# A change to a kernel

A Trainium2 kernel in Tile for eight cores. Each change is traced through the code before it is run; then its result is given, and at the end why.

## The inputs

From the reference program:

~~~python
kernel_name = 'mk_vit_tower_cls_d1_tok_img1024_r4_1e375f'
~~~

The reference program's inputs, by name, type and shape, before any split over the cores:

~~~text
x: bfloat16 [8, 512, 256, 4]
cls_tok: bfloat16 [1, 1, 256]
L0_tok_weight: bfloat16 [256, 4]
L0_tok_weighted_sum: bfloat16 [256, 256]
L0_attn_w_qkv: bfloat16 [768, 256]
L0_attn_b_qkv: bfloat16 [768]
L0_attn_w_out: bfloat16 [256, 256]
L0_attn_b_out: bfloat16 [256]
L0_ffn_W_router: bfloat16 [256, 8]
L0_ffn_W_gate: bfloat16 [8, 256, 512]
L0_ffn_b_gate: bfloat16 [8, 512]
L0_ffn_W_up: bfloat16 [8, 256, 512]
L0_ffn_b_up: bfloat16 [8, 512]
L0_ffn_W_out: bfloat16 [8, 512, 256]
L0_ffn_b_out: bfloat16 [8, 256]
~~~

## The kernel

This version passes the check below. Parts that the changes do not touch are left out, as marked.

~~~python
import numpy as np
import ml_dtypes
import concourse.bass as bass
from concourse import mybir
from concourse.libnrt import PhysicalAddress, logical_to_physical_core_id
from concourse.replica_groups import get_dma_mask_from_physical
BF = mybir.dt.bfloat16
F16 = mybir.dt.float16
U16 = mybir.dt.uint16
F32 = mybir.dt.float32
U32 = mybir.dt.uint32
I32 = mybir.dt.int32
ACT = mybir.ActivationFunctionType
OP = mybir.AluOpType
AX = mybir.AxisListType
NTOK = 513
NP = 528
NQ = 544
NG = 65
TT = 88
E = 8
HALVES = [(0, 257), (257, 271)]
NEWTON = 2
PIECES = [(0, 2), (2, 2), (4, 1), (5, 1)]
def input_shard_spec():
    return {"x": (("core_a", "core_b", "hbm"), None, None, None)}
def _consts():
    q = np.arange(128)
    ident = np.eye(128)
    blk = (q[:, None] // 16 == np.arange(8)[None, :]).astype(np.float64)
# ... lines 31 to 38 left out
def _consts16():
    q = np.arange(128)
    rep2 = 2.0 * (q[:, None] % 16 == q[None, :] % 16)
    itok = np.tile(1 + np.arange(NP)[None, :], (128, 1))
    tok = 1 + q[:, None] + TT * np.arange(6)[None, :]
    return np.concatenate([rep2, itok, tok], 1).astype(np.float16)
def kernel(tc, ins, outs):
# ... lines 46 to 52 left out
    with (
        tc.tile_pool(name="sb", bufs=1) as sb,
        tc.tile_pool(name="wk", bufs=2) as wk,
        tc.tile_pool(name="ps", bufs=4, space=bass.MemoryType.PSUM) as ps,
    ):
        def pst(name, tag="m"):
            return ps.tile([128, 512], F32, name=name, tag=tag, bufs=4 if tag == "m" else 2)
        def psb(name, tag="m"):
            return ps.tile([128, 1024], BF, name=name, tag=tag, bufs=4 if tag == "m" else 2)
# ... lines 62 to 88 left out
def _compute(tc, nc, ins, cnp, cdram, cnp16, cdram16, sb, wk, pst, psb, mine):
    pe, dve, act, pool = nc.tensor, nc.vector, nc.scalar, nc.gpsimd
    if True:
# ... lines 92 to 104 left out
        blk = cst[:, 128:136]
# ... lines 106 to 131 left out
        bout = sb.tile([8, 256], BF, name="bout")
# ... lines 133 to 135 left out
        wf = sb.tile([128, E, 4, 256], BF, name="wf")
        c16 = sb.tile([128, cnp16.shape[1]], F16, name="c16")
        nc.sync.dma_start(out=c16[:], in_=cdram16[:, :])
        rep2 = c16[:, 0:128]
        itok = c16[:, 128:128 + NP]
# ... lines 141 to 150 left out
        for _ in range(8):
            pe.matmul(wps[:, :], lhsT=warm[:, 0:128], rhs=warm[:, :], start=True, stop=True, skip_group_check=True)
# ... lines 153 to 172 left out
        o9 = sb.tile([TT, 9], I32, name="o9")
        h1b, hlo, sq2 = [], [], []
        for pi, (t0, nt) in enumerate(PIECES):
            cn = nt * TT
            for nm, lst in (("h1b", h1b), ("hlo", hlo), ("sqb", sq2)):
                lst.append(sb.tile([128, 2, cn + 40], BF, name=f"{nm}{pi}"))
        def pads():
            pool.memset(hnp[:, 0:1, :], 0.0)
            pool.memset(o9[:], 0)
            for pi, (t0, nt) in enumerate(PIECES):
                for lst in (h1b, hlo, sq2):
# ... lines 184 to 187 left out
        for d in range(4):
            dve.tensor_scalar(out=dg[:, 0, d, :], in0=ident, scalar1=wdf[:, 0, d:d + 1], scalar2=None, op0=OP.mult)
            act.mul(dg[:, 1, d, :], ident, wdf[:, 1, d:d + 1])
        wemb = sb.tile([128, 2, 4, 256], BF, name="wemb", tag="wemb")
        for oc in range(2):
            for ic in range(2):
                p = pst("wembp")
                pe.matmul(p[:, :], lhsT=ws[:, oc, ic * 128:(ic + 1) * 128], rhs=dg[:, oc].rearrange("p d o -> p (d o)"), start=True, stop=True)
                eng = act.copy if ic == 0 else dve.tensor_copy
                eng(out=wemb[:, ic, :, oc * 128:(oc + 1) * 128], in_=p[:, :].rearrange("p (d o) -> p d o", d=4))
        h32 = sb.tile([128, 2, NP], F32, name="h32")
        h16 = sb.tile([128, 2, NP], BF, name="h16")
        for t in range(4):
            p = psb("xtp")
# ... lines 202 to 206 left out
            eng = act.copy if t % 2 == 1 else dve.tensor_copy
            eng(out=xT[:, :, 1 + t * 128:1 + (t + 1) * 128], in_=p[:, :].rearrange("p (k n) -> p k n", k=8))
        def embed(c0, cn, oc):
            p = pst("hp")
            for k in range(8):
                pe.matmul(p[:, 0:cn], lhsT=wemb[:, k // 4, k % 4, oc * 128:(oc + 1) * 128], rhs=xT[:, k, c0:c0 + cn],
                          start=(k == 0), stop=(k == 7 and c0 > 0), skip_group_check=True)
            if c0 == 0:
                pe.matmul(p[:, 0:1], lhsT=clsr[0:1, oc * 128:(oc + 1) * 128], rhs=onerow[:, 0:1], start=False, stop=True, skip_group_check=True)
            act.copy(out=h16[:, oc, c0:c0 + cn], in_=p[:, 0:cn])
            dve.tensor_copy(out=h32[:, oc, c0:c0 + cn], in_=p[:, 0:cn])
        def ln_var(sq, nt, tag):
            var = pst("var", tag)
            for t in range(nt):
                for oc in range(2):
                    pe.matmul(var[0:TT, t:t + 1], lhsT=sq[:, oc, t * TT:(t + 1) * TT], rhs=ones[:, 0:1], start=(oc == 0), stop=(oc == 1), skip_group_check=True)
            return var
        def ln_rstd(var, nt, rs, y32=None):
            x_ = wk.tile([TT, 6], F32, name="lnx")[:, 0:nt]
            y_ = (wk.tile([TT, 6], F32, name="lny") if y32 is None else y32)[:, 0:nt]
            a_ = wk.tile([TT, 6], F32, name="lna")[:, 0:nt]
            dve.tensor_scalar(out=x_, in0=var[0:TT, 0:nt], scalar1=1e-5, scalar2=None, op0=OP.add)
            yield
            dve.tensor_scalar(out=a_.bitcast(I32), in0=x_.bitcast(I32), scalar1=1, scalar2=None, op0=OP.arith_shift_right)
            yield
            dve.tensor_scalar(out=y_.bitcast(I32), in0=a_.bitcast(I32), scalar1=-1.0, scalar2=float(0x5F3759DF), op0=OP.mult, op1=OP.add)
            yield
            for it in range(NEWTON):
                dve.tensor_tensor(out=a_, in0=y_, in1=y_, op=OP.mult)
                yield
                dve.scalar_tensor_tensor(out=a_, in0=a_, scalar=-0.5, in1=x_, op0=OP.mult, op1=OP.mult)
                yield
                if it == NEWTON - 1:
                    dve.scalar_tensor_tensor(out=rs[:, 0, 0:nt], in0=a_, scalar=1.5, in1=y_, op0=OP.add, op1=OP.mult)
                dve.scalar_tensor_tensor(out=y_, in0=a_, scalar=1.5, in1=y_, op0=OP.add, op1=OP.mult)
                yield
            dve.tensor_tensor(out=rs[:, 1, 0:nt], in0=y_, in1=rs[:, 0, 0:nt], op=OP.subtract)
            yield
        def ln_bcast(rs, t0, nt, tag):
            rb = pst("rb", tag)
            for t in range(nt):
                for k in range(2):
                    pe.matmul(rb[:, t * TT:(t + 1) * TT], lhsT=rs[:, k, t0 + t:t0 + t + 1].to_broadcast([TT, 128]), rhs=ident[0:TT, 0:TT], start=(k == 0), stop=(k == 1), skip_group_check=True)
            return rb[:, 0:nt * TT].unsqueeze(1).to_broadcast([128, 2, nt * TT])
        hc1 = sb.tile([128, 2, NP], F32, name="hc1", tag="hc")
        sq1 = sb.tile([128, 2, NP], BF, name="sq1", tag="sq")
        def mean1(c0, cn):
            mean = pst("mean", "t")
            for oc in range(2):
                pe.matmul(mean[:, 0:cn], lhsT=ones[:], rhs=h16[:, oc, c0:c0 + cn], start=(oc == 0), stop=(oc == 1))
            return mean
        def center1(mean, c0, cn):
            dve.tensor_tensor(out=hc1[:, :, c0:c0 + cn], in0=h32[:, :, c0:c0 + cn], in1=mean[:, 0:cn].unsqueeze(1).to_broadcast([128, 2, cn]), op=OP.subtract)
        def square1(c0, cn):
            act.activation(sq1[:, :, c0:c0 + cn], hc1[:, :, c0:c0 + cn], ACT.Square)
# ... lines 262 to 273 left out
        wpos = {sid: j for j, (sid, _) in enumerate(sets)}
        def windows(a, eng, tag="t"):
            grp = sets[a:a + 4]
            n = len(grp)
            p = psb("wop", tag)
# ... lines 279 to 281 left out
            eng(out=wsh[:, a:a + n, :], in_=p[:, 0:n * 256].rearrange("p (s c) -> p s c", s=n))
# ... lines 283 to 285 left out
        def router_weights():
            p = pst("wrm", "t")
            for kc in range(2):
                pe.matmul(p[:, 0:8], lhsT=nones[:], rhs=wr[:, kc, :], start=(kc == 0), stop=(kc == 1), skip_group_check=True)
            dve.tensor_tensor(out=wrf[:], in0=p[:, 0:8].unsqueeze(1).to_broadcast([128, 2, 8]), in1=wr[:], op=OP.add)
            dve.tensor_copy(out=wrh[:], in_=wrf[:])
            dve.tensor_tensor(out=wrl[:], in0=wrf[:], in1=wrh[:], op=OP.subtract)
# ... lines 293 to 296 left out
        for kc in range(2):
            p = psb("wtp", "t")
            for k in range(6):
                pe.transpose(p[:, k * 128:(k + 1) * 128], wqkv[:, k, kc * 128:(kc + 1) * 128], ident)
            wtp.append(p)
        windows(0, act.copy, "acc")
        var1 = ln_var(sq1, 6, "acc")
        for kc, p in enumerate(wtp):
            act.copy(out=wqT[:, kc, :], in_=p[:, 0:256])
            for dup in range(2):
                act.copy(out=wkT[:, kc, :, dup, :], in_=p[:, 256:512].rearrange("c (g d) -> c g d", d=16))
            act.copy(out=wvT[:, kc].rearrange("c d g -> c g d"), in_=p[:, 512:768].rearrange("c (g d) -> c g d", d=16))
        rs1 = wk.tile([TT, 2, 6], BF, name="lnrs")
# ... lines 310 to 312 left out
        dve.tensor_copy(out=blkf[:], in_=blk)
        lq = sb.tile([8, 4, 32], BF, name="lq")
        dve.tensor_copy(out=lq[:], in_=bq[:].unsqueeze(1).to_broadcast([8, 4, 32]))
        next(lnc)
        lk = sb.tile([16, 8, 16], BF, name="lk")
        dve.tensor_copy(out=lk[:], in_=bkv[:, 0, :].unsqueeze(1).to_broadcast([16, 8, 16]))
        lvt = sb.tile([16, 16], BF, name="lvt")
        p = psb("lvp", "acc")
# ... lines 321 to 324 left out
        dve.tensor_reduce(out=par16[:], in_=d16[0:16, :].rearrange("p (a t) -> p t a", t=2), axis=AX.X, op=OP.add)
        next(lnc)
        lv = sb.tile([16, 4, 2, 16], BF, name="lv")
        for d2 in range(2):
            dve.tensor_scalar(out=lv[:, :, d2, :], in0=lvt[:].unsqueeze(1).to_broadcast([16, 4, 16]), scalar1=par16[:, d2:d2 + 1], scalar2=None, op0=OP.mult)
            next(lnc)
        pair = sb.tile([16, 8], BF, name="pair")
        dve.tensor_tensor(out=pair[:], in0=d16[0:16, 0:16:2], in1=d16[0:16, 1:16:2], op=OP.add)
        next(lnc)
        bT = sb.tile([128, 32], F32, name="bT")
        p = pst("btp", "acc")
        pe.matmul(p[:, 0:8], lhsT=lq[:].rearrange("k a b -> k (a b)"), rhs=ident[0:8, 0:8], start=True, stop=True, skip_group_check=True)
        pe.matmul(p[:, 8:24], lhsT=lk[:].rearrange("k a b -> k (a b)"), rhs=ident[0:16, 0:16], start=True, stop=True, skip_group_check=True)
        pe.matmul(p[:, 24:32], lhsT=lv[:].rearrange("k a b c -> k (a b c)"), rhs=pair[:], start=True, stop=True, skip_group_check=True)
        dve.tensor_copy(out=bT[:], in_=p[:, 0:32])
        windows(4, act.copy, "t")
        for _ in lnc:
            pass
        boT = sb.tile([128, 2], F32, name="boT")
        p = pst("bop", "acc")
        for oc in range(2):
            pe.matmul(p[:, oc:oc + 1], lhsT=bo[0:1, oc * 128:(oc + 1) * 128], rhs=onerow[:, 0:1], start=True, stop=True, skip_group_check=True)
        dve.tensor_copy(out=boT[:], in_=p[:, 0:2])
        bguT = sb.tile([128, 64], F32, name="bguT")
        p = psb("bgp", "acc")
        pe.transpose(p[:, 0:64], bgu[:, :], ident[0:64, 0:64])
        act.copy(out=bguT[:], in_=p[:, 0:64])
        nident = sb.tile([128, 128], BF, name="nident")
        act.mul(nident[:], ident, -1.0)
        for (t0, nt) in ((0, 3), (3, 3)):
            c0, cn = t0 * TT, nt * TT
            rbb = ln_bcast(rs1, t0, nt, "m")
            dve.tensor_tensor(out=hn[:, :, c0:c0 + cn], in0=hc1[:, :, c0:c0 + cn], in1=rbb, op=OP.mult)
        windows(8, act.copy)
        for oc in range(2):
            pool.tensor_scalar(out=h32[:, oc, :], in0=h32[:, oc, :], scalar1=boT[:, oc:oc + 1], scalar2=None, op0=OP.add)
# ... lines 361 to 366 left out
        def qkv(nheads, per, width, boff, wsel, rsel, dst, on_act):
            for i, b0 in enumerate(range(0, nheads, per)):
                nb = min(per, nheads - b0)
                p = pst("qkv")
                n = nb * width
                for hh in range(nb):
                    for kc in range(2):
                        for v in range(4):
                            pe.matmul(p[32 * v:32 * v + 32, hh * width:(hh + 1) * width], lhsT=wsel(kc, b0 + hh), rhs=rsel(kc, v),
                                      start=(kc == 0), stop=(kc == 1), skip_group_check=True, tile_position=(0, 32 * v))
# ... lines 377 to 379 left out
                else:
                    dve.tensor_tensor(out=dst[:, :, b0:b0 + nb].rearrange("p g h -> p h g"), in0=p[:, 0:n].rearrange("p (h i) -> p h i", i=width),
                                      in1=bT[:, boff + b0:boff + b0 + nb].unsqueeze(2).to_broadcast([128, nb, width]), op=OP.add)
        qkv(8, 3, 136, 0, lambda kc, h: wqT[:, kc, 32 * h:32 * h + 32], lambda kc, v: hv[kc][:, :, v, :], qd, (0, 0, 0))
        for k in range(8):
            dve.tensor_scalar(out=qx[:, :, k, :], in0=qd[:], scalar1=blkf[:, k:k + 1], scalar2=None, op0=OP.mult)
# ... lines 386 to 389 left out
        for k in (0,):
            pool.tensor_scalar(out=vx[:, :, k, :], in0=vd[:], scalar1=blkf[:, k:k + 1], scalar2=None, op0=OP.mult)
# ... lines 392 to 394 left out
        st = [{} for _ in blocks]
        def scores(j, half):
            t0, t1 = blocks[j]
            if half == 0:
                st[j].update(s=pst("s"), m=(t1 - t0) * 4, nb=t1 - t0)
            s_ = st[j]["s"]
            for t in (range(t0, t0 + 3) if half == 0 else range(t0 + 3, t1)):
                for b in range(4):
                    for sp in range(2):
                        g = (2 * t + sp) * 4 + b
                        c = ((t - t0) * 4 + b) * 16
                        pe.matmul(s_[64 * sp:64 * sp + 64, c:c + 16], lhsT=qxv[:, g, :], rhs=kd[:, g, :], start=(t == t0 and b == 0), stop=False,
                                  skip_group_check=True, tile_position=(0, 64 * sp))
        def rowmax(j):
            m = st[j]["m"]
            mx = wk.tile([128, 24], BF, name="smx")
            dve.tensor_reduce(out=mx[:, 0:m], in_=st[j]["s"][:, 0:m * 16].rearrange("p (i g) -> p i g", g=16), axis=AX.X, op=OP.max)
            st[j]["mx"] = mx
        def expo(j):
            m, s_ = st[j]["m"], st[j]["s"]
            pe.matmul(s_[:, 0:m * 16].rearrange("p (i g) -> p i g", g=16), lhsT=nident[:], rhs=st[j]["mx"][:, 0:m].unsqueeze(2).to_broadcast([128, m, 16]), start=False, stop=True, skip_group_check=True)
            pex = wk.tile([128, 24, 16], BF, name="pex", bufs=3)
            act.activation(pex[:, 0:m], s_[:, 0:m * 16].rearrange("p (i g) -> p i g", g=16), ACT.Exp, scale=1.0 / 16.0)
            st[j]["pex"] = pex
        def norm(j, eng):
            m, pex = st[j]["m"], st[j]["pex"]
            zs = wk.tile([128, 24], F32, name="zs", bufs=3)
            dve.tensor_reduce(out=zs[:, 0:m], in_=pex[:, 0:m], axis=AX.X, op=OP.add)
            dve.reciprocal(out=zs[:, 0:m], in_=zs[:, 0:m])
            pn = wk.tile([128, 24, 2, 16], BF, name="pn", bufs=3)
            eng.tensor_tensor(out=pn[:, 0:m], in0=pex[:, 0:m].unsqueeze(2).to_broadcast([128, m, 2, 16]), in1=zs[:, 0:m].unsqueeze(2).unsqueeze(3).to_broadcast([128, m, 2, 16]), op=OP.mult)
            st[j]["pn"] = pn
        def transp(j):
            nb, pn = st[j]["nb"], st[j]["pn"]
            tp = psb("tp", "t")
            for t in range(nb):
                pe.transpose(tp[:, t * 128:(t + 1) * 128], pn[:, 4 * t:4 * t + 4].rearrange("p a b c -> p (a b c)"), ident)
            pt = wk.tile([128, 6, 128], BF, name="ptile")
            act.copy(out=pt[:, 0:nb, :], in_=tp[:, 0:nb * 128].rearrange("p (t c) -> p t c", c=128))
            st[j]["pt"] = pt
        def attend(j):
            t0, t1 = blocks[j]
            pt = st[j]["pt"]
            ov = pst("ov", "acc")
            i0, i1 = 4 * t0, min(4 * t1, NG)
            for t in range(t0, t1):
                for k8 in range(8):
# ... lines 442 to 445 left out
                    pe.matmul(ov[64 * s:64 * s + 64, (i - i0) * 16:(i - i0 + 1) * 16], lhsT=vxv[:, kap, :], rhs=pt[:, t - t0, k8 * 16:(k8 + 1) * 16],
                              start=True, stop=True, skip_group_check=True, tile_position=(0, 64 * s))
# ... lines 448 to 453 left out
        def vxd(k):
            dve.tensor_scalar(out=vx[:, :, k, :], in0=vd[:], scalar1=blkf[:, k:k + 1], scalar2=None, op0=OP.mult)
# ... lines 456 to 489 left out
        dve.tensor_scalar(out=oall[:, :, 64], in0=oall[:, :, 64], scalar1=blkf[:, 0:1], scalar2=None, op0=OP.mult)
# ... lines 491 to 495 left out
        rows = [(t0 * TT, nt * TT) for (t0, nt) in PIECES]
        NPC = len(PIECES)
# ... lines 498 to 504 left out
        for h in range(16):
            for par in range(2):
                s = (h + 8 * par) % 16
                base = 32 * h + (h + 8 * par) // 16
                jobs.append((h, par, s, base, 33 if par == 0 else 32))
                if s > 8:
                    jobs.append((h, par, 16 + s, base + 1, 32))
        ys = [None] * NPC
        def yview(pi):
            return ys[pi][:, :].rearrange("p (o n) -> p o n", o=2)[:, :, 0:rows[pi][1]]
        def cols(a, pi):
            c0, cn = rows[pi]
            return a[:, :, c0:c0 + cn]
        def body(a, pi):
            return a[pi][:, :, 0:rows[pi][1]]
        def outproj(pi):
            c0, cn = rows[pi]
            y = ys[pi] = pst("y")
            first = True
            for oc in range(2):
                yo = oc * 256
                for (h, par, sid, r0, nu) in jobs:
                    lo, hi = max(r0, c0), min(r0 + nu, c0 + cn)
                    if lo < hi:
                        a = par + 2 * (lo - r0)
                        n = hi - lo
                        pe.matmul(y[:, yo + lo - c0:yo + hi - c0], lhsT=wsh[:, wpos[sid], oc * 128:(oc + 1) * 128], rhs=oall[:, (h % 2) * 8 + h // 2, a:a + 2 * (n - 1) + 1:2],
                                  start=first, stop=False, skip_group_check=True)
                        first = False
                        yield
                if c0 + cn > NTOK:
                    pe.matmul(y[:, yo + NTOK - c0:yo + cn], lhsT=warm[0:8, 0:128], rhs=warm[0:8, 0:c0 + cn - NTOK], start=False, stop=False, skip_group_check=True)
# ... lines 537 to 539 left out
        def add_out(pi):
            dve.tensor_tensor(out=h1v(pi), in0=yview(pi), in1=cols(h32, pi), op=OP.add)
            act.copy(out=body(h1b, pi), in_=h1v(pi))
        def low_out(pi, eng):
            eng.tensor_tensor(out=body(hlo, pi), in0=h1v(pi), in1=body(h1b, pi), op=OP.subtract)
        def mean_out(pi):
            c0, cn = rows[pi]
            m = means[pi] = pst("mean", "m")
            for kc in range(2):
                pe.matmul(m[:, 0:cn], lhsT=nones[:], rhs=h1b[pi][:, kc, 0:cn], start=(kc == 0), stop=(kc == 1), skip_group_check=True)
        def center_out(pi):
            c0, cn = rows[pi]
            dve.tensor_tensor(out=cols(hc2, pi), in0=h1v(pi), in1=means[pi][:, 0:cn].unsqueeze(1).to_broadcast([128, 2, cn]), op=OP.add)
        def square_out(pi):
            act.activation(body(sq2, pi), cols(hc2, pi), ACT.Square)
        NV = [TT] * 5 + [NTOK - 5 * TT]
        mx = sb.tile([TT, 6, 8], F32, name="mx")
        ix = sb.tile([TT, 6, 8], U32, name="ix")
        oh = sb.tile([TT, 2, 6, 8], BF, name="oh")
        oht = sb.tile([TT, 2, 6, 8], F16, name="oht")
        ohm = sb.tile([TT, 2, 6, 8], F32, name="ohm")
        rf = sb.tile([TT, 2, 6], F32, name="rf")
        asl = sb.tile([TT, 2, 6, 128], F16, name="asl", tag="wemb")
        adl = sb.tile([TT, 2, 6, 128], F16, name="adl", tag="wqkv")
        zps = [None] * NPC
        lgb = []
        def logits(pi):
            nt = PIECES[pi][1]
            if pi % 2 == 0:
                lgb.append(pst("lg", "t"))
            p = zps[pi] = lgb[-1][:, (pi % 2) * 32:(pi % 2) * 32 + 32]
            terms = ((h1b, wrh), (h1b, wrl), (hlo, wrh))
            for j in range(nt):
                n = 0
                for a, w in terms:
                    for kc in range(2):
                        pe.matmul(p[:, j * 8:j * 8 + 8], lhsT=a[pi][:, kc, j * TT:j * TT + 128], rhs=w[:, kc, :], start=(n == 0), stop=(n == 2 * len(terms) - 1), skip_group_check=True)
                        n += 1
        def fronts():
            for pi, (j0, nt) in enumerate(PIECES):
                for j in range(nt):
                    dve.max(out=mx[:, j0 + j, :], in_=zps[pi][0:TT, j * 8:j * 8 + 8])
                    yield
            for pi, (j0, nt) in enumerate(PIECES):
                for j in range(nt):
                    dve.max_index(out=ix[:, j0 + j, :], in_max=mx[:, j0 + j, :], in_values=zps[pi][0:TT, j * 8:j * 8 + 8])
                    yield
            dve.tensor_tensor(out=oh[:], in0=iota8[0:TT, :].unsqueeze(1).unsqueeze(2).to_broadcast([TT, 2, 6, 8]),
                              in1=ix[:, :, 0:2].rearrange("p j k -> p k j").unsqueeze(3).to_broadcast([TT, 2, 6, 8]), op=OP.is_equal)
            yield
        cum = pst("cum", "acc")
        cst0 = [True]
        def cmm(o, lhsT, rhs):
            pe.matmul(o, lhsT=lhsT, rhs=rhs, start=cst0[0], stop=False, skip_group_check=True)
            cst0[0] = False
        def cumsum(js):
            for j in js:
                v = NV[j]
                for k in range(2):
                    cmm(cum[:, j * 8:j * 8 + 8], tri[0:v, :], oh[0:v, k, j, :])
                if j < 5:
                    for k in range(2):
                        cmm(cum[:, (j + 1) * 8:48].rearrange("p (j e) -> p j e", e=8), onesb[:, :], oh[:, k, j:j + 1, :].to_broadcast([TT, 5 - j, 8]))
        def totals():
            for j in range(6):
                for k in range(2):
                    cmm(cum[:, 64:72], onesb[0:NV[j], :], oh[0:NV[j], k, j, :])
        def onehots(dst, v):
            for j in range(0, 6, 2):
                for k in range(2):
                    dve.tensor_tensor(out=dst[:, k, j:j + 2, :], in0=i128[0:TT, :].unsqueeze(1).to_broadcast([TT, 2, 128]), in1=v[:, k, j:j + 2].unsqueeze(2).to_broadcast([TT, 2, 128]), op=OP.is_equal)
                    yield
        def rank():
            cv = cum[0:TT, 0:48].rearrange("p (j e) -> p j e", e=8).unsqueeze(1).to_broadcast([TT, 2, 6, 8])
            tmp = wk.tile([TT, 2, 6, 8], F32, name="rtmp")
            dve.tensor_tensor(out=tmp[:], in0=cv, in1=oh[:], op=OP.mult)
            yield
            dve.tensor_reduce(out=rf[:], in_=tmp[:], axis=AX.X, op=OP.add)
            yield
            dve.tensor_tensor(out=oht[:], in0=oh[:], in1=tokf[:].unsqueeze(1).unsqueeze(3).to_broadcast([TT, 2, 6, 8]), op=OP.mult)
            yield
            yield from onehots(asl, rf)
        stmp = sb.tile([TT, 2, 6, 9], F32, name="stmp")
        bt = sb.tile([TT, 2, 6, 8], F16, name="bt")
        btk = sb.tile([TT, 2, 6, 8], F16, name="btk")
        btw = sb.tile([TT, 2, 6, 8], F16, name="btw")
        ohw = sb.tile([TT, 2, 6, 8], F16, name="ohw")
        e9 = sb.tile([TT, 9], F32, name="e9")
# ... lines 628 to 659 stand in the diff
            rk = wk.tile([TT, 2, 6], I32, name="rk")
            rlo = wk.tile([TT, 2, 6], I32, name="rlo")
            rhi = wk.tile([TT, 2, 6], I32, name="rhi")
            yi = wk.tile([TT, 8], I32, name="yi")
            dve.tensor_copy(out=rk[:], in_=rf[:])
            dve.tensor_scalar(out=yi[:], in0=cum[0:TT, 64:72], scalar1=-1.0, scalar2=0.0, op0=OP.add, op1=OP.max)
            dve.scalar_tensor_tensor(out=ohm[:], in0=cv, scalar=128.0, in1=oh[:], op0=OP.is_ge, op1=OP.mult)
            yield
            dve.tensor_scalar(out=rlo[:], in0=rk[:], scalar1=127, scalar2=None, op0=OP.bitwise_and)
            dve.tensor_scalar(out=o9[:, 1:9], in0=yi[:], scalar1=7, scalar2=None, op0=OP.arith_shift_right)
            dve.tensor_scalar(out=rhi[:], in0=rk[:], scalar1=7, scalar2=None, op0=OP.arith_shift_right)
            yield
# ... lines 672 to 677 stand in the diff
            dve.tensor_tensor(out=stmp[:].rearrange("p k j e -> p (k j) e")[:, :, 0:8], in0=ohm[:].rearrange("p k j e -> p (k j) e"), in1=e9[:, 0:8].unsqueeze(1).to_broadcast([TT, 12, 8]), op=OP.mult)
            cmpt = wk.tile([TT, 8, 8], F32, name="cmpt")
            dve.tensor_tensor(out=cmpt[:], in0=e9[:, 1:9].unsqueeze(1).to_broadcast([TT, 8, 8]), in1=ctab[0:TT, :].rearrange("p (t e) -> p t e", e=8), op=OP.is_le)
            yield
            next(ad)
            ts = wk.tile([TT, 2, 6], F32, name="ts")
            dve.tensor_reduce(out=ts[:], in_=stmp[:], axis=AX.X, op=OP.add)
            et = wk.tile([TT, 8], F32, name="et")
            dve.tensor_reduce(out=et[:], in_=cmpt[:], axis=AX.X, op=OP.add)
            yield
            next(ad)
            dve.tensor_tensor(out=bt[:].rearrange("p k j s -> p (k j) s"), in0=i16[0:TT, 8:16].unsqueeze(1).to_broadcast([TT, 12, 8]), in1=ts[:].rearrange("p k j -> p (k j)").unsqueeze(2).to_broadcast([TT, 12, 8]), op=OP.is_equal)
            dve.tensor_scalar(out=eti[:], in0=et[:], scalar1=7.0, scalar2=None, op0=OP.min)
            dve.tensor_scalar(out=ohe[:], in0=et[0:8, :], scalar1=7.0, scalar2=iopf[0:8, :], op0=OP.min, op1=OP.is_equal)
            yield
            next(ad)
            dve.tensor_tensor(out=btk[:], in0=bt[:], in1=tokf[:].unsqueeze(1).unsqueeze(3).to_broadcast([TT, 2, 6, 8]), op=OP.mult)
# ... lines 695 to 751 stand in the diff
                act.copy(out=ewT[:, c0:c0 + cn], in_=p[0:8, 0:cn])
                yield
        def hnv(c0, cn):
            return hnp[:, 1 + c0:1 + c0 + cn, :].rearrange("p n k -> p k n")
        def ln2_rb(t0, nt):
            rb = pst("rb", "t")
            for t in range(nt):
                pe.matmul(rb[:, t * TT:(t + 1) * TT], lhsT=rs2[:, t0 + t:t0 + t + 1].to_broadcast([TT, 128]), rhs=ident[0:TT, 0:TT], start=True, stop=True, skip_group_check=True)
            return rb
        def ln2_hn(t0, nt):
            c0, cn = t0 * TT, nt * TT
            rb = ln2_rb(t0, nt)
            dve.tensor_tensor(out=hnv(c0, cn), in0=hc2[:, :, c0:c0 + cn], in1=rb[:, 0:cn].unsqueeze(1).to_broadcast([128, 2, cn]), op=OP.mult)
        def ln2_hn_pool(t0, nt):
            c0, cn = t0 * TT, nt * TT
            rb = ln2_rb(t0, nt)
            rbs = wk.tile([128, 176], F32, name="rbs")
            act.copy(out=rbs[:, 0:cn], in_=rb[:, 0:cn])
            pool.tensor_tensor(out=hnv(c0, cn), in0=hc2[:, :, c0:c0 + cn], in1=rbs[:, 0:cn].unsqueeze(1).to_broadcast([128, 2, cn]), op=OP.mult)
        def ln2_var():
            var = pst("var", "acc")
            for i in range(2):
                pe.matmul(var[:, 0:6], lhsT=onerow[0:1, 0:128], rhs=epsr[0:1, 6 * i:6 * i + 6], start=(i == 0), stop=False, skip_group_check=True)
            for pi, (t0, nt) in enumerate(PIECES):
                for j in range(nt):
                    for oc in range(2):
                        pe.matmul(var[:, t0 + j:t0 + j + 1], lhsT=sq2[pi][:, oc, j * TT:j * TT + 128], rhs=ones[:, 0:1], start=False, stop=(oc == 1), skip_group_check=True)
            return var
        def rstd2(var):
            x_ = var[0:TT, 0:6]
            y_ = wk.tile([TT, 6], F32, name="lny2")
            a_ = wk.tile([TT, 6], F32, name="lna2")
            dve.tensor_scalar(out=y_[:].bitcast(I32), in0=x_.bitcast(I32), scalar1=-0.5, scalar2=float(0x5F3759DF), op0=OP.mult, op1=OP.add)
            yield
            for it in range(NEWTON):
                dve.tensor_tensor(out=a_[:], in0=y_[:], in1=y_[:], op=OP.mult)
                yield
                dve.scalar_tensor_tensor(out=a_[:], in0=a_[:], scalar=-0.5, in1=x_, op0=OP.mult, op1=OP.mult)
                yield
                if it == NEWTON - 1:
                    dve.scalar_tensor_tensor(out=rs2[:], in0=a_[:], scalar=1.5, in1=y_[:], op0=OP.add, op1=OP.mult)
                    dve.scalar_tensor_tensor(out=y32[:], in0=a_[:], scalar=1.5, in1=y_[:], op0=OP.add, op1=OP.mult)
                else:
                    dve.scalar_tensor_tensor(out=y_[:], in0=a_[:], scalar=1.5, in1=y_[:], op0=OP.add, op1=OP.mult)
                yield
        def run(g, n=None):
            k = 0
            for _ in g:
                k += 1
                if n is not None and k >= n:
                    return
        def take(g, n=1):
            for _ in range(n):
                next(g, None)
        def zip_run(*gs):
            gs = list(gs)
            while gs:
                for g in list(gs):
                    try:
                        next(g)
                    except StopIteration:
                        gs.remove(g)
        dummy = []
        def warmup(n):
            if not dummy:
                dummy.append(pst("warmps"))
            for _ in range(n):
                pe.matmul(dummy[0][:, :], lhsT=warm[:, 0:128], rhs=warm[:, :], start=True, stop=True, skip_group_check=True)
        rs2 = wk.tile([TT, 6], BF, name="lnrs2")
        y32 = wk.tile([TT, 6], F32, name="y32")
        run(outproj(0))
        add_out(0)
        low_out(0, pool)
        run(outproj(1))
        add_out(1)
        low_out(1, pool)
        run(outproj(2))
        add_out(2)
        low_out(2, pool)
        mean_out(0)
        run(outproj(3))
        add_out(3)
        mean_out(1)
        center_out(0)
        logits(0)
        low_out(3, dve)
        logits(1)
        center_out(1)
        square_out(0)
        square_out(1)
        mean_out(2)
        logits(2)
        mean_out(3)
        logits(3)
        run(fronts())
        cumsum(range(6))
        center_out(2)
        square_out(2)
        center_out(3)
        square_out(3)
        totals()
        var = ln2_var()
        warmup(3)
        nr = rstd2(var)
        rk_ = rank()
        take(rk_)
        take(nr)
        take(rk_)
# ... lines 860 to 872 stand in the diff
        def load_regs():
# ... lines 874 to 879 stand in the diff
        sm = [sma[:, t, :] for t in range(16)]
        hus = {}
        sgs = {}
        def wsel(w, t, a, sl):
            if t < 8:
                return w[:, t, a, sl]
            return w[:, bass.ds(regs[t - 8], 1), a, sl].rearrange("p a b -> p (a b)")
        def bias(t, g):
            if t < 8:
# ... lines 889 to 981 stand in the diff
~~~

## The check

Each version is built for the chip and then run in the instruction-level simulator with its race detector on. The run must end, and the outputs must be finite and agree with the reference within bounds. A version can fail by a data race, a semaphore race, a deadlock, NaN or inf, wrong values, a read of memory that it has not written, or a refusal by the build. The simulator fills memory that was never written with NaN and refuses most reads of bytes that still belong to an earlier tile. Tile gives a tile its slot at its first write; tiles of one tag take their slots in the order in which the code first writes them, while other ready work may be reordered; a deadlock over slots is found when the kernel is built.

## Change 1, to the kernel above

~~~diff
--- before.py
+++ after.py
@@ -628,32 +628,31 @@
         xs_ = sb.tile([128, 16], F32, name="xslot")
         wsl = sb.tile([128, 16], F32, name="wslot")
         idx = sb.tile([128, 16, 8], U16, name="idx")
+        nov = sb.tile([TT, 1], I32, name="nov")
         eti = sb.tile([TT, 8], I32, name="eti")
         ohe = sb.tile([8, 8], BF, name="ohe")
         biasd = sb.tile([128, 8, 8], F32, name="biasd")
         hga = sb.tile([128, 16, 128, 2], BF, name="hga", tag="eC")
         hg = [hga[:, t] for t in range(16)]
-        def slotsum(a, b, tag="t"):
-            p = pst("xsl", tag)
+        def slotsum(a, b, p):
             n = 0
             for j in range(6):
                 for k in range(2):
-                    pe.matmul(p[:, 0:8], lhsT=a[0:NV[j], k, j, :], rhs=b[0:NV[j], k, j, :], start=(n == 0), stop=(n == 11), skip_group_check=True)
+                    pe.matmul(p, lhsT=a[0:NV[j], k, j, :], rhs=b[0:NV[j], k, j, :], start=(n == 0), stop=(n == 11), skip_group_check=True)
                     n += 1
-            return p
-        def indices(a, b, o):
-            p = slotsum(a, b, "m")
+        def indices(a, b, o, p, q):
+            slotsum(a, b, p)
             xb = wk.tile([128, 8, 8], F16, name="xb")
-            dve.tensor_tensor(out=xb[:], in0=p[:, 0:8].unsqueeze(2).to_broadcast([128, 8, 8]), in1=blk.unsqueeze(1).to_broadcast([128, 8, 8]), op=OP.mult)
-            yield
-            q = pst("idxp", "t")
-            pe.matmul(q[:, 0:64], lhsT=rep2, rhs=xb[:].rearrange("p t g -> p (t g)"), start=True, stop=True, skip_group_check=True)
-            dve.tensor_copy(out=idx[:, o:o + 8, :].rearrange("p t g -> p (t g)"), in_=q[:, 0:64])
-            dve.tensor_copy(out=xs_[:, o:o + 8], in_=p[:, 0:8])
-            yield
+            dve.tensor_tensor(out=xb[:], in0=p.unsqueeze(2).to_broadcast([128, 8, 8]), in1=blk.unsqueeze(1).to_broadcast([128, 8, 8]), op=OP.mult)
+            yield
+            pe.matmul(q, lhsT=rep2, rhs=xb[:].rearrange("p t g -> p (t g)"), start=True, stop=True, skip_group_check=True)
+            yield
+            dve.tensor_copy(out=idx[:, o:o + 8, :].rearrange("p t g -> p (t g)"), in_=q)
             for c in range(2):
                 t0 = o + 4 * c
                 pool.indirect_copy(hga[:, t0:t0 + 4].rearrange("p t n k -> p (t n) k"), hnp[:, :, :], idx[:, t0:t0 + 4, :].rearrange("p t g -> p (t g)"), i_know_this_is_slow=True)
+            yield
+            act.copy(out=xs_[:, o:o + 8], in_=p)
             yield
         def overflow():
             cv = cum[0:TT, 0:48].rearrange("p (j e) -> p j e", e=8).unsqueeze(1).to_broadcast([TT, 2, 6, 8])
@@ -672,6 +671,7 @@
             ad = onehots(adl, rlo)
             next(ad)
             dve.tensor_tensor_scan(out=e9[:], data0=dec9[0:TT, :], data1=o9[:], initial=7.0, op0=OP.add, op1=OP.add)
+            dve.tensor_scalar(out=nov[:], in0=e9[:, 8:9], scalar1=1.0, scalar2=None, op0=OP.add)
             dve.tensor_tensor(out=stmp[:, :, :, 8], in0=ix[:, :, 0:2].rearrange("p j k -> p k j"), in1=rhi[:], op=OP.add)
             yield
             next(ad)
@@ -695,57 +695,49 @@
             yield
             next(ad)
             yield
-        def overflow2():
-            yield from indices(adl, btk, 8)
-            p = pst("bdp", "t")
+        def bias_d():
+            p = misc[:, 80:144]
             for g in range(8):
                 pe.matmul(p[:, g * 8:(g + 1) * 8], lhsT=bge[:, g, :], rhs=ohe[:], start=True, stop=True, skip_group_check=True)
-            dve.tensor_copy(out=biasd[:].rearrange("p g t -> p (g t)"), in_=p[:, 0:64])
-            yield
+            act.copy(out=biasd[:].rearrange("p g t -> p (g t)"), in_=p)
         ewT = sb.tile([8, NP], BF, name="ewT")
         ow = sb.tile([TT, 2, 6, 8], BF, name="ow")
         def weights(y32):
             ex = wk.tile([TT, 6, 8], F32, name="ex")
-            dve.tensor_tensor(out=ex[:], in0=mx[:], in1=mx[:, :, 0:1].to_broadcast([TT, 6, 8]), op=OP.subtract)
-            yield
-            dve.tensor_tensor(out=ex[:], in0=ex[:], in1=y32[:].unsqueeze(2).to_broadcast([TT, 6, 8]), op=OP.mult)
+            pool.tensor_tensor(out=ex[:], in0=mx[:], in1=mx[:, :, 0:1].to_broadcast([TT, 6, 8]), op=OP.subtract)
+            pool.tensor_tensor(out=ex[:], in0=ex[:], in1=y32[:].unsqueeze(2).to_broadcast([TT, 6, 8]), op=OP.mult)
+            yield
             th = wk.tile([TT, 6, 8], F32, name="th")
             act.activation(th[:], ex[:], ACT.Tanh, scale=0.5)
             yield
             dn = wk.tile([TT, 6, 8], F32, name="dn")
-            dve.tensor_scalar(out=dn[:], in0=th[:], scalar1=-0.5, scalar2=0.5, op0=OP.mult, op1=OP.add)
+            pool.tensor_scalar(out=dn[:], in0=th[:], scalar1=-0.5, scalar2=0.5, op0=OP.mult, op1=OP.add)
             yield
             dve.reciprocal(out=dn[:], in_=dn[:])
             yield
-            dve.tensor_scalar(out=ex[:], in0=dn[:], scalar1=-1.0, scalar2=None, op0=OP.add)
+            pool.tensor_scalar(out=ex[:], in0=dn[:], scalar1=-1.0, scalar2=None, op0=OP.add)
             yield
             z = wk.tile([TT, 6], F32, name="z")
             dve.tensor_reduce(out=z[:], in_=ex[:], axis=AX.X, op=OP.add)
-            yield
             den = wk.tile([TT, 6], F32, name="den")
             dve.scalar_tensor_tensor(out=den[:], in0=z[:], scalar=1e-8, in1=dn[:, :, 1], op0=OP.mult, op1=OP.add)
-            yield
             dve.reciprocal(out=den[:], in_=den[:])
             yield
             w12 = wk.tile([TT, 2, 6], F32, name="w12")
-            dve.tensor_tensor(out=w12[:], in0=ex[:, :, 0:2].rearrange("p j k -> p k j"), in1=den[:].unsqueeze(1).to_broadcast([TT, 2, 6]), op=OP.mult)
-            yield
+            pool.tensor_tensor(out=w12[:], in0=ex[:, :, 0:2].rearrange("p j k -> p k j"), in1=den[:].unsqueeze(1).to_broadcast([TT, 2, 6]), op=OP.mult)
             w8 = w12[:].unsqueeze(3).to_broadcast([TT, 2, 6, 8])
-            dve.tensor_tensor(out=ohw[:], in0=oh[:], in1=w8, op=OP.mult)
-            yield
-            dve.tensor_tensor(out=btw[:], in0=bt[:], in1=w8, op=OP.mult)
-            yield
-            dve.tensor_tensor(out=ow[:], in0=oh[:], in1=w8, op=OP.mult)
-            yield
-            p = slotsum(asl, ohw)
-            dve.tensor_copy(out=wsl[:, 0:8], in_=p[:, 0:8])
-            yield
-            p = slotsum(adl, btw)
-            dve.tensor_copy(out=wsl[:, 8:16], in_=p[:, 0:8])
+            pool.tensor_tensor(out=ohw[:], in0=oh[:], in1=w8, op=OP.mult)
+            pool.tensor_tensor(out=btw[:], in0=bt[:], in1=w8, op=OP.mult)
+            pool.tensor_tensor(out=ow[:], in0=oh[:], in1=w8, op=OP.mult)
+            yield
+        def weights_pe():
+            slotsum(asl, ohw, misc[:, 144:152])
+            slotsum(adl, btw, misc[:, 152:160])
+            act.copy(out=wsl[:], in_=misc[:, 144:160])
             yield
             for pi, (t0, nt) in enumerate(PIECES):
                 c0, cn = rows[pi]
-                p = pst("ewtp", "t")
+                p = misc[:, 160 + 176 * (pi % 2):336 + 176 * (pi % 2)]
                 for j in range(nt):
                     for k in range(2):
                         pe.matmul(p[0:8, j * TT:(j + 1) * TT], lhsT=ow[:, k, t0 + j, :], rhs=ident[0:TT, 0:TT], start=(k == 0), stop=(k == 1), skip_group_check=True)
@@ -860,13 +852,13 @@
         take(nr)
         take(rk_)
         zip_run(nr, rk_)
-        ixs = indices(asl, oht, 0)
+        xi, xq = pst("xsl", "m"), pst("idxp", "t")
+        ixs = indices(asl, oht, 0, xi[:, 0:8], xq[:, 0:64])
         ln2_hn_pool(0, 2)
         ln2_hn(4, 2)
         take(ixs)
         ln2_hn(2, 2)
-        take(ixs)
-        take(ixs)
+        take(ixs, 3)
         warmup(4)
         run(overflow())
         regs = []
@@ -874,6 +866,9 @@
             _, r = nc.values_load_multi_w_load_instructions(eti[0:1, 0:8], engines=[mybir.EngineType.PE], min_val=0, max_val=7,
                                                             skip_runtime_bounds_check_because="the expert index is a count of eight comparisons, clamped to 7")
             regs.extend(r)
+        def load_count():
+            return nc.values_load(nov[0:1, 0:1], engines=[mybir.EngineType.PE, mybir.EngineType.Activation, mybir.EngineType.DVE], min_val=0, max_val=8,
+                                  skip_runtime_bounds_check_because="the count of 128-row tiles beyond one per expert is at most 8")
         eoa = sb.tile([128, 16, 256], BF, name="eoa", tag="wsh")
         sma = sb.tile([128, 16, NP], BF, name="sma", tag="u1")
         eo = [eoa[:, t, :] for t in range(16)]
@@ -889,93 +884,161 @@
                 c = (g // 4) * 32 + t * 4 + g % 4
                 return bguT[:, c:c + 1]
             return biasd[:, g, t - 8:t - 7]
+        ndown = [0]
         def down(t):
-            p = pst("eop", "acc")
+            o = 256 * (ndown[0] % 2)
+            ndown[0] += 1
             for mc in range(4):
-                pe.matmul(p[:, 0:256], lhsT=hus[t][:, mc, :], rhs=wsel(wf, t, mc, slice(0, 256)), start=(mc == 0), stop=(mc == 3), skip_group_check=True)
-            act.copy(out=eo[t], in_=p[:, 0:256])
-        def spread(t):
-            dve.tensor_scalar(out=sm[t], in0=itok, scalar1=xs_[:, t:t + 1], scalar2=wsl[:, t:t + 1], op0=OP.is_equal, op1=OP.mult)
+                pe.matmul(eop[:, o:o + 256], lhsT=hus[t][:, mc, :], rhs=wsel(wf, t, mc, slice(0, 256)), start=(mc == 0), stop=(mc == 3), skip_group_check=True)
+            act.copy(out=eo[t], in_=eop[:, o:o + 256])
+        def spread(t, eng):
+            eng.tensor_scalar(out=sm[t], in0=itok, scalar1=xs_[:, t:t + 1], scalar2=wsl[:, t:t + 1], op0=OP.is_equal, op1=OP.mult)
+        groups = [0]
+        def bank(name):
+            tag = "t" if (groups[0] // 2) % 3 == 0 else "m"
+            groups[0] += 1
+            return pst(name, tag)
         def gates_mm(t):
-            p = sgs[t] = pst("pg")
+            p = sgs[t]
             for mc in range(4):
                 for kc in range(2):
                     pe.matmul(p[:, mc * 128:(mc + 1) * 128], lhsT=wsel(wg, t, kc, slice(mc * 128, (mc + 1) * 128)), rhs=hg[t][:, :, kc], start=(kc == 0), stop=(kc == 1), skip_group_check=True)
                     yield
+        def gates(u):
+            for t in u:
+                sgs[t] = bank("pg")
+            return [gates_mm(t) for t in u]
         def gates_act(t):
             p = sgs[t]
             sg = sgs[t] = wk.tile([128, 4, 128], BF, name="sg", bufs=4)
             for mc in range(4):
                 act.activation(sg[:, mc, :], p[:, mc * 128:(mc + 1) * 128], ACT.Silu, bias=bias(t, mc))
         def ups_mm(t):
-            p = hus[t] = pst("pu")
+            p = hus[t]
             for mc in range(4):
                 for kc in range(2):
                     pe.matmul(p[:, mc * 128:(mc + 1) * 128], lhsT=wsel(wu, t, kc, slice(mc * 128, (mc + 1) * 128)), rhs=hg[t][:, :, kc], start=(kc == 0), stop=(kc == 1), skip_group_check=True)
                     yield
+        def ups(u):
+            for t in u:
+                hus[t] = bank("pu")
+            return [ups_mm(t) for t in u]
         def ups_dve(t):
             p = hus[t]
             hu = hus[t] = wk.tile([128, 4, 128], BF, name="hu", bufs=4)
             for mc in range(4):
                 dve.scalar_tensor_tensor(out=hu[:, mc, :], in0=p[:, mc * 128:(mc + 1) * 128], scalar=bias(t, 4 + mc), in1=sgs[t][:, mc, :], op0=OP.add, op1=OP.mult)
-        spq = []
-        def spreads(n):
-            for _ in range(n):
-                if len(spq) < 16:
-                    spread(len(spq))
-                    spq.append(1)
+                yield
+        accs = []
+        def acc_bias():
+            a0, a1 = pst("acc0", "t"), pst("acc1", "t")
+            accs.extend([(a0, 0, 256), (a1, 0, 256), (misc, 0, 88), (misc, 256, 88)])
+            for pi in range(NPC):
+                c0, cn = rows[pi]
+                for dc in range(2):
+                    pe.matmul(accv(pi, dc), lhsT=bout[:, dc * 128:(dc + 1) * 128], rhs=ewT[:, c0:c0 + cn], start=(dc == 0 and pi < 3), stop=False, skip_group_check=True)
+        def accv(pi, dc):
+            a, o, w = accs[pi]
+            return a[:, o + dc * w:o + dc * w + rows[pi][1]]
+        def combine_tile(pi, t):
+            c0, cn = rows[pi]
+            for dc in range(2):
+                pe.matmul(accv(pi, dc), lhsT=eo[t][:, dc * 128:(dc + 1) * 128], rhs=sm[t][:, c0:c0 + cn], start=False, stop=False, skip_group_check=True)
         def combine(pi):
             c0, cn = rows[pi]
-            acc = pst("acc", "m")
-            for dc in range(2):
-                pe.matmul(acc[:, dc * 256:dc * 256 + cn], lhsT=bout[:, dc * 128:(dc + 1) * 128], rhs=ewT[:, c0:c0 + cn], start=(dc == 0), stop=False, skip_group_check=True)
-            for t in range(16):
-                for dc in range(2):
-                    pe.matmul(acc[:, dc * 256:dc * 256 + cn], lhsT=eo[t][:, dc * 128:(dc + 1) * 128], rhs=sm[t][:, c0:c0 + cn], start=False, stop=(t == 15), skip_group_check=True)
+            for t in CORDER:
+                combine_tile(pi, t)
                 yield
             fo = wk.tile([128, 2, 176], BF, name="fo")
-            dve.tensor_tensor(out=fo[:, :, 0:cn], in0=acc[:, :].rearrange("p (o n) -> p o n", o=2)[:, :, 0:cn], in1=body(h1b, pi), op=OP.add)
+            a, o, w = accs[pi]
+            dve.tensor_tensor(out=fo[:, :, 0:cn], in0=a[:, o:o + 2 * w].rearrange("p (o n) -> p o n", o=2)[:, :, 0:cn], in1=body(h1b, pi), op=OP.add)
             yield
             nt = PIECES[pi][1]
-            p = psb("fot", "t")
+            p = psb("fot", "m")
             for j in range(nt):
                 for dc in range(2):
                     pe.transpose(p[0:TT, j * 256 + dc * 128:j * 256 + (dc + 1) * 128], fo[:, dc, j * TT:(j + 1) * TT], ident)
             act.copy(out=mine[pi][:], in_=p[0:TT, 0:nt * 256].rearrange("p (t c) -> p t c", t=nt))
             yield
-        order = [(0,), (1,)] + [(2 + i, 8 + i) for i in range(6)] + [(14,), (15,)]
-        prev = []
-        done = 0
-        def background():
-            load_regs()
-            yield
-            yield from weights(y32)
-        bg = background()
-        for u in order:
-            zip_run(*[gates_mm(t) for t in u])
+        eop = pst("eop", "acc")
+        misc = pst("misc", "acc")
+        U = [(0, 1), (2, 3), (4, 8), (5, 9), (6, 10), (7, 11)]
+        CORDER = [0, 1, 2, 3, 8, 4, 9, 5, 10, 6, 7, 11]
+        take(ixs)
+        wts = weights(y32)
+        take(wts, 3)
+        ixd = indices(adl, btk, 8, misc[:, 0:8], misc[:, 16:80])
+        zip_run(*gates(U[0]))
+        for t in U[0]:
+            gates_act(t)
+        zip_run(*ups(U[0]))
+        take(ixd)
+        bias_d()
+        g1 = gates(U[1])
+        run(g1[0])
+        take(ixd)
+        run(g1[1])
+        run(ups_dve(0))
+        take(ixd)
+        run(ups_dve(1))
+        take(ixd)
+        for t in U[1]:
+            gates_act(t)
+        zip_run(*ups(U[1]))
+        load_regs()
+        for t in U[0]:
+            down(t)
+        run(ups_dve(2))
+        take(wts)
+        run(ups_dve(3))
+        take(wts, 2)
+        wpe = weights_pe()
+        for i in range(2, 6):
+            u = U[i]
+            zip_run(*gates(u))
             for t in u:
                 gates_act(t)
-            zip_run(*[ups_mm(t) for t in u])
-            if u[0] == 0:
-                run(overflow2())
-            for t in prev:
+            if i == 2:
+                take(wts, 2)
+            zip_run(*ups(u))
+            for t in U[i - 1]:
                 down(t)
-            take(bg, 2)
+            if i == 3:
+                take(wpe, 3)
+                for t in range(4):
+                    spread(t, pool)
+            if i == 4:
+                take(wpe, 3)
+                novr = load_count()
             for t in u:
-                ups_dve(t)
-                take(bg, 2)
-            done += len(u)
-            if done >= 8:
-                spreads(2 * len(u))
-            prev = u
-        run(bg)
-        for t in prev:
+                run(ups_dve(t))
+            if i >= 3:
+                for t in CORDER[4 + 3 * (i - 3):7 + 3 * (i - 3)]:
+                    spread(t, dve)
+        acc_bias()
+        def extra(u):
+            zip_run(*gates(u))
+            for t in u:
+                gates_act(t)
+            zip_run(*ups(u))
+            for t in u:
+                run(ups_dve(t))
+                spread(t, dve)
+                down(t)
+            for pi in range(NPC):
+                for t in u:
+                    combine_tile(pi, t)
+        with tc.If(novr > 4):
+            extra((12, 13))
+            with tc.If(novr > 6):
+                extra((14, 15))
+        cg = [combine(pi) for pi in range(NPC)]
+        run(cg[0], 10)
+        for t in U[5]:
             down(t)
-        spreads(16)
-        cg = [combine(pi) for pi in range(NPC)]
-        run(cg[0], 17)
+        run(cg[0], 3)
         for pi in range(1, NPC):
             run(cg[pi], 5)
             run(cg[pi - 1])
-            run(cg[pi], 12)
+            run(cg[pi], 8)
         run(cg[-1])
~~~

### Trace

1. The diff, hunk by hunk.
   - Hunk 1: adds the SBUF tile `nov`. `slotsum` and `indices` now take PSUM views instead of allocating tiles. `act.copy` now writes `xs_`, after the indirect copies.
   - Hunk 2: `nov` is written from `e9[:, 8:9]`.
   - Hunk 3: `overflow2` becomes `bias_d` on `misc[:, 80:144]`. The `tensor_tensor` and `tensor_scalar` calls of `weights` move to pool. `weights_pe` uses `misc[:, 144:512]`.
   - Hunk 4: `xi` (tag "m") and `xq` (tag "t") are passed to `indices`, and the `take` counts change.
   - Hunk 5: `load_count` on PE, Activation and DVE.
   - Hunk 6: long-lived `eop` and `misc` (tag "acc"), `bank()` tag rotation, `acc_bias` with `acc0`/`acc1` (tag "t"), `extra` under two `tc.If` blocks, and a new main sequence.

2. `indices`, token side. It yields after `xb`, after the `q` matmul, after the index copy with the pool copies, and after the `xs_` copy. The `take(ixs)` runs the first part and `take(ixs, 3)` the other three, so `idx[:, 0:8]`, `hga[:, 0:8]` and `xs_[:, 0:8]` are all issued there. `ln2_hn(2, 2)` precedes the pool copies, so all six token groups of `hnp` are written first. The later `take(ixs)` only ends the generator. Does `xq` starve `rb` in tag "t"? The `rb` tiles are each read once by a multiply or a copy, and `xq` is first written after them, so slots return in order.

3. `indices`, overflow side. `take(ixd)` appears four times: `xb`; the `q` matmul; `idx[:, 8:16]` plus pool copies; `xs_[:, 8:16]`. The first reader of `hg[8]` is the gates of U[2], later in code order. `btk` and `adl` come from `run(overflow())`, which is earlier. This is covered.

4. Tag "acc", two slots. The last earlier users are `cum` and `var`. `cum` is last read in `overflow`, `var` in `rstd2`, both before `misc` is first written by `ixd` and `eop` by `down(0)`. Nothing later asks for "acc", so `eop` and `misc` may stay.

5. `misc` columns: 0:8, 16:80, 80:144, 144:152, 152:160, 160:336, 336:512. Width 352 in two 176 pieces ends at exactly 512. Could one group's start clear another's unfinished sum? Each `slotsum` issues its twelve matmuls together, and the index, bias and `ewT` groups follow in code order on PE; a finished sum keeps its data, since the Trainium skill's PSUM page says the start flag clears bits and not data. In `acc_bias`, pieces 2 and 3 share `misc`: start is true only for pi=2, dc=0, which clears the bank's bits, so columns 88:176, 256:344 and 344:432 are overwritten by their first matmul. The sums are seeded correctly.

6. `weights` yields after ex, tanh, dn, reciprocal, ex-1, den, and the `ow` products: seven. The takes are 3, 1, 2, 2, which complete it before `weights_pe` is advanced. `weights_pe` yields once for `wsl` and four times for `ewT`; two takes of 3 finish it before `acc_bias`. Pool operands here, such as `mx`, `y32`, `th`, `dn`, `den`, `oh` and `bt`, are all SBUF, so the rule that GpSimd cannot reach PSUM is kept.

7. `down` alternates halves of `eop`, with 256 columns each. PE writing one half while ACT reads the other would be a bank conflict, but both are accesses to one tile and Tile serializes the two engines per bank.

8. `load_count` covers PE, Activation and DVE. Inside `extra` the instructions are matmuls, `act.activation`/`act.copy`, and `dve` work including `spread(t, dve)`. No pool instruction is there, so the engine list fits. The exact count in `e9[:, 8]` depends on `dec9`, whose lines are left out.

9. `bank()` rotation. Tag is "t" if `(groups[0] // 2) % 3 == 0`, else "m". Each `gates(u)` or `ups(u)` call makes two tiles, so pair numbers are: U[0] gates 0 ("t"), U[0] ups 1 ("m"), U[1] gates 2 ("m"), U[1] ups 3 ("t"), U[2] gates 4 ("m"), U[2] ups 5 ("m"), U[3] gates 6 ("t"), U[3] ups 7 ("m"), U[4] gates 8 ("m"), U[4] ups 9 ("t"), U[5] gates 10 ("m"), U[5] ups 11 ("m"). Tag "m" has four slots and "t" two. Gate tiles end at `gates_act`, up tiles at `ups_dve`. At U[5] both pairs are in "m", four tiles, while U[4]'s ups sat in "t"; all drain through ACT and DVE. No stall up to here.

10. After the loop `groups[0]` is 24. `acc_bias()` then runs `a0, a1 = pst("acc0", "t"), pst("acc1", "t")` and writes both at once with the bias matmuls of pieces 0 and 1. From `pst`, `bufs=4 if tag == "m" else 2`, so these two 2 KiB tiles fill tag "t". Who reads them last? `combine(0)` and `combine(1)`, in `dve.tensor_tensor(out=fo..., in0=a[...]`, issued after both `tc.If` blocks.

11. What does `extra((12, 13))` ask for? `gates(u)` calls `bank("pg")` with `groups[0]` = 24 and 25: 24 // 2 = 12, and 12 % 3 = 0, so both tiles have tag "t". Their first writes are the gate matmuls inside the If. Both slots are owned by `acc0` and `acc1`. Those are released only after `combine`, which also follows, through `combine_tile(pi, t)` inside `extra`, accumulations that depend on the gates. The gate matmul waits for a slot and the slot's release waits for work behind the gate matmul.

12. Could reordering help? Could the gate tiles be written before `acc0`? Tiles of one tag are first written in code order, so `acc0` and `acc1` come first; and the If is a discrete unit, with nothing after it moved in. Could the runtime count skip it? The body is traced and allocated at build whatever `novr` is. The four "m" slots do not serve tag "t". In the nested If, pair 14 is "m" and pair 15 is "t" again, so it would meet the same cycle.

13. `combine` tail: `CORDER` has 12 entries; `run(cg[0], 10)` uses the first ten, up to tile 6, with U[5] = 7, 11 downed before the last two. `fot` uses "m", which is free. Nothing else is found.

14. Weighing: the slot cycle in steps 10 to 12 depends only on printed tags, buffer counts and the pair number 12, so it holds on every schedule, and it should be met when the slots are assigned, before any simulation. Forecast: the build should find that the gate tiles of 12 and 13 can never get a "t" slot, a deadlock.

Verdict before the run: it deadlocks (chance of passing: 4 in 100).

### Result

The version deadlocked.

~~~text
concourse.bass_interp.DeadlockException: Deadlock detected!
Tile every2_2362 (needed by I-2365, InstRemoteDMABroadcastHostgenTriggerAnt from kernel.py::67) is waiting for a slot of tag 'eC' of pool 'sb' (bufs=1); all of that tag's slots are held by hga_1187.
Tile hu_2102 (needed by I-2055, BassTileConditionalBlock from kernel.py::1031) is waiting for a slot of tag 'hu' (without tag= or offset=, a tile's tag is its name) of pool 'wk' (bufs=4); only 2 of that tag's slots are held (by hu_2033, hu_2038), but this control-flow block can't start until as many are free as its body uses.
If the tiles on a line above must be live at the same time, raise bufs= for their tag or give some of them another tag.
Core 0, ins I-2225, InstMatmult from kernel.py::946 deadlocked waiting for instruction I-2055, BassTileConditionalBlock from kernel.py::1031 to start in instruction I-2225
Core 0, ins I-2225, InstMatmult from kernel.py::946 deadlocked waiting for instruction I-2126, InstMatmult from kernel.py::946 to start in instruction I-2225
Core 0, ins I-2225, InstMatmult from kernel.py::946 deadlocked waiting for instruction I-2211, InstMatmult from kernel.py::946 to start in instruction I-2225
Core 0, ins I-2227, InstMatmult from kernel.py::946 deadlocked waiting for instruction I-2226, InstMatmult from /o
~~~

## Trying a fix

The message puts `hu_2102`, tile 12's `hu`, on the block at line 1031, `with tc.If(novr > 4):`. Tag `hu` has `bufs=4`; tiles 7 and 11 hold two (`hu_2033`, `hu_2038`), and the nested If raises the body's demand from two to four. Their release, `down(t)` for U[5], follows the block and shares `eop` with it. Matmuls at 946, `combine_tile`, wait behind it, and `every2_2362` waits for `hga_1187`. The list is cut. The trace missed this one. Its steps 10 to 12 name another cycle, pair 12 against `acc0`/`acc1` in tag "t", which the printed part does not show. A repair can lower each block's demand and keep its banks out of "t". Two successive Ifs need two `hu` slots each; raising `bufs` would cost SBUF. From `groups[0]` 24, `bank` must return "m".

~~~diff
--- before.py
+++ after.py
@@ -896,5 +896,5 @@
         groups = [0]
         def bank(name):
-            tag = "t" if (groups[0] // 2) % 3 == 0 else "m"
+            tag = "t" if groups[0] < 24 and (groups[0] // 2) % 3 == 0 else "m"
             groups[0] += 1
             return pst(name, tag)
@@ -1031,6 +1031,6 @@
         with tc.If(novr > 4):
             extra((12, 13))
-            with tc.If(novr > 6):
-                extra((14, 15))
+        with tc.If(novr > 6):
+            extra((14, 15))
         cg = [combine(pi) for pi in range(NPC)]
         run(cg[0], 10)
~~~

Each block now asks for two `hu` slots, which are free beside tiles 7 and 11, and four "m" banks, which U[5] gives back through `gates_act` and `ups_dve`. A count above 6 is also above 4, so the successive Ifs run the same tiles. `acc0` and `acc1` keep "t", and `eop` and `misc` keep "acc". The risk left is a later fault that the deadlock hid, in the left-out lines or in the register read of `nov`. Chance of passing: 72 in 100.

The patched version passed the check.

The pass confirms the two edits together; neither ran alone, and nothing ran on a chip. They cure the `hu` demand and the "t" cycle. Given up is the nesting: the test `novr > 6` is now made also when the count is at most 4, and `extra((14, 15))` is scheduled as a block of its own. `down` for U[5] still follows both blocks. No other printed place needs mending.

## Why change 1 failed

The rule comes from the message: a control-flow block does not start until as many slots are free as its body uses. So a tile whose last reader comes after the block, and cannot move ahead of it, takes a slot away from the body.

Before the change there was no `tc.If`. In the main loop the `down(t)` calls of the previous pair came before `ups_dve(t)` of the next, so in code order at most two `hu` tiles were live at once.

The second cycle follows from tag order: `acc0` and `acc1` are first written before the tiles of pair 12, hold both "t" slots, and are read last in `combine`, after the Ifs. Before the change `combine` took its `acc` tile from "m" after all the gates and ups. No run shows which cycle alone would stop the build.

On a chip. The build stops while the instructions are being ordered, so no program exists and nothing reaches a chip.

The trace in hindsight. The forecast reached the deadlock at the right block, but by another tag than the one printed. Its deciding steps 10 to 12 hold: tiles kept across the `tc.If` by readers after it. The patched version removes that cycle too; that it alone stops the build is not run.

Step 13 is false where it says "Nothing else is found". It had tiles 7 and 11 "downed" late, yet never counted `hu`.

Step 8 left the exact count to left-out lines, which neither cycle needs. The result settles that the block must have its slots before it starts.

To carry over. When a change puts tile allocations inside a `tc.If`, count for every tag the slots held by tiles whose last reader comes after the block and cannot move ahead of it, and add the slots that the other tiles of the whole body, nested arms included, use. A sum within the tag's `bufs` leaves the block the slots that the message asks for before it starts.
